# A change to a kernel

A Trainium2 kernel in Tile. Each change is traced through the code before it is run; then its result is given, and at the end why.

## The inputs

From the reference program:

~~~python
kernel_name = 'mk_decoder_preln_d4_seqx_r8_5da453'
~~~

The reference program's inputs, by name, type and shape:

~~~text
x: float32 [32, 128, 128]
ctx_1024: float32 [32, 128, 128]
mask_BxS2_ik0: int32 [32, 128]
mask_BxSxS2_fk0: float32 [32, 128, 128]
L0_attn_in_proj_w: float32 [800, 128]
L0_attn_conv_w: float32 [512, 4]
L0_attn_conv_b: float32 [512]
L0_attn_dt_bias: float32 [32]
L0_attn_A_log: float32 [32]
L0_attn_D_skip: float32 [32]
L0_attn_norm_w: float32 [256]
L0_attn_out_proj_w: float32 [128, 256]
L0_attn_ln_w: float32 [128]
L0_attn_ln_b: float32 [128]
L0_xattn_Wq1: float32 [128, 512]
L0_xattn_Wk1: float32 [128, 512]
L0_xattn_Wv1: float32 [128, 512]
L0_xattn_Wk2: float32 [128, 512]
L0_xattn_Wv2: float32 [128, 512]
L0_xattn_Wo: float32 [512, 128]
L0_xattn_bo: float32 [128]
L0_ffn_gate_w: float32 [16, 128]
L0_ffn_gate_bias: float32 [16]
L0_ffn_Wg: float32 [16, 64, 128]
L0_ffn_Wu: float32 [16, 64, 128]
L0_ffn_Wd: float32 [16, 128, 64]
L0_ffn_Ws_g: float32 [128, 128]
L0_ffn_Ws_u: float32 [128, 128]
L0_ffn_Ws_d: float32 [128, 128]
L1_attn_Wc_down: float32 [128, 64]
L1_attn_Wq_up: float32 [64, 128]
L1_attn_Wkv_up: float32 [64, 16]
L1_attn_Wc_proj: float32 [128, 128]
L1_xattn_Wq: float32 [128, 128]
L1_xattn_bq: float32 [128]
L1_xattn_Wk: float32 [128, 128]
L1_xattn_bk: float32 [128]
L1_xattn_Wv: float32 [128, 128]
L1_xattn_bv: float32 [128]
L1_xattn_Wo: float32 [128, 128]
L1_xattn_bo: float32 [128]
L1_ffn_rw1: float32 [128, 128]
L1_ffn_rb1: float32 [128]
L1_ffn_rw2: float32 [128, 8]
L1_ffn_rb2: float32 [8]
L1_ffn_ew1: float32 [8, 128, 256]
L1_ffn_eb1: float32 [8, 256]
L1_ffn_ew2: float32 [8, 256, 128]
L1_ffn_eb2: float32 [8, 128]
L2_attn_wq: float32 [128, 128]
L2_attn_bq: float32 [128]
L2_attn_wk: float32 [128, 128]
L2_attn_bk: float32 [128]
L2_attn_wv: float32 [128, 128]
L2_attn_bv: float32 [128]
L2_xattn_wq: float32 [128, 128]
L2_xattn_wk: float32 [128, 128]
L2_xattn_wv: float32 [128, 128]
L2_xattn_fc_w: float32 [128, 128]
L2_xattn_fc_b: float32 [128]
L2_xattn_rel_table: float32 [511, 16]
L2_ffn_Wr: float32 [128, 8]
L2_ffn_Wu: float32 [7, 128, 512]
L2_ffn_Wg: float32 [7, 128, 512]
L2_ffn_Wd: float32 [7, 512, 128]
L2_ffn_Wu_s: float32 [128, 512]
L2_ffn_Wg_s: float32 [128, 512]
L2_ffn_Wd_s: float32 [512, 128]
L3_attn_key_param: float32 [1, 32, 128]
L3_attn_Wq: float32 [128, 128]
L3_attn_bq: float32 [128]
L3_attn_Wk: float32 [128, 128]
L3_attn_bk: float32 [128]
L3_attn_Wv: float32 [128, 128]
L3_attn_bv: float32 [128]
L3_attn_Wo: float32 [128, 128]
L3_attn_bo: float32 [128]
L3_xattn_Wout: float32 [128, 128]
L3_xattn_bout: float32 [128]
L3_ffn_weight_q: int8 [128, 128]
L3_ffn_weight_scale: float32 [128]
L3_ffn_bias: float32 [128]
~~~

## The kernel

This version passes the check below. Parts that the changes do not touch are left out, as marked.

~~~python
from contextlib import ExitStack
import numpy as np
import concourse.bacc as bacc
import concourse.bass as bass
import concourse.tile as tile
from concourse import mybir
from concourse.bass_utils import run_bass_kernel_spmd
F32 = mybir.dt.float32
BF16 = mybir.dt.bfloat16
I32 = mybir.dt.int32
I8 = mybir.dt.int8
AF = mybir.ActivationFunctionType
# ... lines 13 to 15 left out
B, S, D = 32, 128, 128
# ... lines 17 to 19 left out
G = 8
J = 4
UNIT = 1536
EPS = 1e-5
NEG = -(2.0**99)
class Columns:
    def __init__(self):
        self.at, self.parts, self.n = {}, [], 0
    def add(self, name, a):
        a = np.asarray(a)
        assert a.ndim == 2 and a.shape[0] <= 128, (name, a.shape)
        self.at[name] = (a.shape[0], self.n, a.shape[1])
        self.parts.append(a)
        self.n += a.shape[1]
# ... lines 34 to 38 left out
    def view(self, t, name, rows=None):
        r, c, n = self.at[name]
        return t[0 : rows or r, c : c + n]
def constants():
    p = np.arange(128)
    c = Columns()
    c.add("ident", np.eye(128))
    c.add("upper", (p[:, None] <= p[None, :]) * 1.0)
    c.add("causal", np.where(p[None, :] > p[:, None], NEG, 0.0))
    c.add("ones4", np.broadcast_to(np.repeat(np.eye(4), 8, 1).reshape(1, -1), (128, 128)))
    head = p // 32 * 8 + p % 8
    c.add("spread", (head[:, None] == np.arange(256)[None, :] // 8) * (p[:, None] % 32 // 8 == 1) * 1.0)
    c.add("count", np.broadcast_to(np.arange(40), (128, 40)))
    c.add("row", p[:, None] * 1.0)
    c.add("hm16", (p[:, None] // 8 == np.arange(16)[None, :]) * 1.0)
    c.add("m4", (p[:, None] // 32 == np.arange(4)[None, :]) * 1.0)
# ... lines 55 to 57 left out
    for e in (4, 8, 16):
        i = np.arange(e)
        c.add(f"tri{e}", np.broadcast_to(((i[None, :] < i[:, None]) * 1.0).reshape(1, -1), (128, e * e)))
    c.add("ones", np.ones((128, 128)))
    c.add("nhalf", np.full((128, 4), -0.5))
# ... lines 63 to 66 left out
def by_slot(w):
    o = np.zeros((w.shape[0], 4, 4, 4, 8), np.float32)
# ... lines 69 to 71 left out
def layout(i):
    first, small, rows, wide = Columns(), Columns(), Columns(), Columns()
    w = i["L0_attn_in_proj_w"].T
    first.add("zd", np.concatenate([w[:, :256], w[:, 768:]], 1))
    first.add("xbc", w[:, 256:768])
    first.add("out", split(i["L0_attn_out_proj_w"].T))
    first.add("cw", split(i["L0_attn_conv_w"]))
    first.add("cb", split(i["L0_attn_conv_b"][:, None]))
    first.add("norm_w", split(i["L0_attn_norm_w"][:, None]))
    first.add("D", split(np.repeat(i["L0_attn_D_skip"], 8)[:, None]))
    first.add("flip", np.eye(128)[::-1])
    p, q = np.arange(128), np.arange(64)
    first.add("hm24", (p[:, None] % 8 == np.arange(8)[None, :]) * (p[:, None] % 32 < 24) * 1.0)
    first.add("upper64", (p[:, None] <= p[None, :]) * (p[:, None] // 64 == p[None, :] // 64) * 1.0)
    first.add("fold64", (p[:, None] % 64 <= q[None, :]) * 1.0)
    first.add("past64", (q[:, None] > q[None, :]) * 1.0)
    first.add("acausal", np.where(q[None, :] < p[:, None] % 64, NEG, 0.0))
    for name in ("A_log", "dt_bias", "ln_w", "ln_b"):
        wide.add("m_" + name, i["L0_attn_" + name][None])
    wide.add("gate_bias", i["L0_ffn_gate_bias"][None])
# ... lines 92 to 100 stand in the diff
    small.add("a1_k", np.tile(i["L1_attn_Wkv_up"][:, :8], (1, 16)))
    small.add("a1_v", i["L1_attn_Wkv_up"][:, 8:])
    small.add("a1_o", i["L1_attn_Wc_proj"])
    for name in ("Wq", "Wk", "Wv", "Wo"):
        w = i["L1_xattn_" + name].T
        small.add("x1_" + name, w)
        small.add("a3_" + name, i["L3_attn_" + name])
    for name in ("wq", "wk", "wv"):
        small.add("a2_" + name, i["L2_attn_" + name].T)
        w = i["L2_xattn_" + name].T
        small.add("x2_" + name, w)
    small.add("x2_fc", i["L2_xattn_fc_w"].T)
    small.add("f2_Wr", i["L2_ffn_Wr"])
    small.add("a3_kp", i["L3_attn_key_param"][0].T)
    small.add("x3_W", i["L3_xattn_Wout"].T)
    for name in ("L1_xattn_bq", "L2_attn_bq", "L2_attn_bk", "L3_attn_bq", "L3_attn_bk", "L1_ffn_rb1"):
# ... lines 117 to 123 stand in the diff
    small.add("f0_sg", i["L0_ffn_Ws_g"].T)
    small.add("f0_su", i["L0_ffn_Ws_u"].T)
    small.add("f0_sd", i["L0_ffn_Ws_d"].T)
    units = []
    def unit(*parts):
        n = sum(a.shape[1] for a in parts)
        units.append(np.concatenate([*parts, np.zeros((128, UNIT - n), np.float32)], 1))
# ... lines 131 to 135 left out
    up = i["L1_ffn_ew1"].transpose(1, 0, 2).reshape(128, 2048)
    down = split(i["L1_ffn_ew2"].reshape(2048, 128))
    unit(up[:, :1024])
    unit(up[:, 1024:], down[:, :512])
# ... lines 140 to 143 left out
    experts = np.concatenate([np.concatenate(parts, 1) for parts in experts], 0)
    return first, small, wide, rows, np.concatenate(units, 1), experts
def program(ctx, tc, cols, x, ctxt, mask, drop, dfirst, dsmall, dwide, drows, dunits, dexperts, dconst, drel, dwq, out):
    nc = tc.nc
    V, A, P, T, SY = nc.vector, nc.scalar, nc.gpsimd, nc.tensor, nc.sync
    cfirst, csmall, cwide, crows, cconst = cols
    const = ctx.enter_context(tc.tile_pool(name="const", bufs=1))
    units = ctx.enter_context(tc.tile_pool(name="units", bufs=4))
    big = ctx.enter_context(tc.tile_pool(name="big", bufs=1))
    mid = ctx.enter_context(tc.tile_pool(name="mid", bufs=1))
    sm = ctx.enter_context(tc.tile_pool(name="sm", bufs=4))
    dram = ctx.enter_context(tc.tile_pool(name="dram", bufs=1, space=bass.MemoryType.DRAM))
    pp = ctx.enter_context(tc.tile_pool(name="pp", bufs=2, space=PSUM))
    def ps(shape=(128, 512), dtype=F32):
        return pp.tile(list(shape), dtype, tag="ps", name="ps", bufs=2)
    def two(shape=(128, 2, 512)):
        return pp.tile(list(shape), F32, tag="two", name="two", bufs=2)
    def acc(shape=(128, 512)):
        return pp.tile(list(shape), F32, tag="acc", name="acc", bufs=2)
    def gbig(shape=(128, 2048), dtype=F32):
        return big.tile(list(shape), dtype, tag="gbig", name="gbig", bufs=3)
    def bbig(shape=(128, 2048)):
        return big.tile(list(shape), F32, tag="bbig", name="bbig", bufs=4)
    def gmid(shape=(128, 512), dtype=F32):
        return mid.tile(list(shape), dtype, tag="gmid", name="gmid", bufs=10)
    def bmid(shape=(128, 512)):
        return mid.tile(list(shape), F32, tag="bmid", name="bmid", bufs=5)
    def small(*shape):
        n = int(np.prod(shape))
        return sm.tile([128, *shape], F32, tag=f"s{n}", name="s", bufs=4 if n < 128 else 2)
    def mm(o, lhsT, rhs, start=True, stop=True):
        T.matmul(o, lhsT=lhsT, rhs=rhs, start=start, stop=stop)
    def flat(t):
        return t.rearrange("p a b -> p (a b)")
    def bc(ap, axis, n):
        ap = ap.unsqueeze(axis)
        shape = list(ap.shape)
        shape[axis] = n
        return ap.to_broadcast(shape)
# ... lines 183 to 191 left out
    K = {n: cconst.view(cs, n) for n in cconst.at}
    ident = K["ident"]
    xg = []
    for i in range(G):
        t = const.tile([128, J, D], F32, name=f"x{i}")
        SY.dma_start(out=t, in_=x[i * J : i * J + J].rearrange("b s d -> s b d"))
        xg.append(t)
        if i == 0:
            w0 = units.tile([128, cfirst.n], F32, tag="unit", name="w0")
# ... lines 201 to 207 left out
    W0 = {n: cfirst.view(w0, n) for n in cfirst.at}
    WW = {n: cwide.view(ww, n, 128) for n in cwide.at}
    WR = {n: crows.view(wr, n) for n in crows.at}
    W = {n: csmall.view(ws, n) for n in csmall.at}
# ... lines 212 to 214 left out
            t = units.tile([128, UNIT], F32, tag="unit", name=f"u{u}")
            SY.dma_start(out=t, in_=dunits[:, u * UNIT : (u + 1) * UNIT])
            U[u] = t
    ones1 = K["ones"][0:1, :]
# ... lines 219 to 221 left out
    identb = const.tile([128, 128], BF16, name="identb")
    V.tensor_copy(identb, ident)
# ... lines 224 to 228 left out
    ctxT = [const.tile([128, 512], F32, name=f"ctxT{i}") for i in range(G)]
    def load_ctx(i):
        t = gmid((128, J, D))
        SY.dma_start(out=t, in_=ctxt[i * J : i * J + J].rearrange("b s d -> s b d"))
        return t
    def transposed(t, o, e=None):
        p = ps()
        for j in range(J):
            T.transpose(p[:, j * 128 : (j + 1) * 128], t[:, j, :], ident)
        (e or evac)(o, p)
        return o
    def norm(src, o, by=None, by2=None):
        st, mv, rs = small(J, 6), small(J, 2), small(J)
        for j in range(J):
            V.bn_stats(st[:, j, :], src[:, j, :])
        for j in range(J):
            V.bn_aggr(mv[:, j, :], st[:, j, :])
        if by is not None:
            P.tensor_tensor(rs, mv[:, :, 1], by2, ALU.mult)
            P.tensor_scalar(rs, rs, EPS, None, ALU.add)
        else:
            P.tensor_scalar(rs, mv[:, :, 1], EPS, None, ALU.add)
        P.tensor_tensor(rs, rs, K["nhalf"], ALU.pow)
        if by is not None:
# ... lines 253 to 266 stand in the diff
    def layernorm_act(i):
        xn = mid.tile([128, J, D], F32, tag="xn", name="xn", bufs=2)
        xnT = mid.tile([128, 512], F32, tag="xnT", name="xnT", bufs=2)
        norm_act(xg[i], xn)
        transposed(xn, xnT, A.copy)
        return xnT
    def layernorm(i, xn=None, xnT=None):
        if xn is None:
            xn = mid.tile([128, J, D], F32, tag="xn", name="xn", bufs=2)
            xnT = mid.tile([128, 512], F32, tag="xnT", name="xnT", bufs=2)
        norm(xg[i], xn)
        transposed(xn, xnT, A.copy)
        return xn, xnT
    def add_x(i, p):
        V.tensor_tensor(xg[i], xg[i], p, ALU.add)
    def add_out(i, oT):
        o = bmid()
        evac(o, oT)
        p = ps((128, J, 128))
        for j in range(J):
            T.transpose(p[:, j, :], o[:, j * 128 : (j + 1) * 128], ident)
        add_x(i, p)
    def first_k(v, e, k, sel=None):
        tile_of = bmid if e < 16 else bbig
        gt, eq = tile_of((128, J, e, e)), tile_of((128, J, e, e))
        other, own = bc(v, 2, e), bc(v, 3, e)
        V.tensor_tensor(gt, other, own, ALU.is_gt)
        V.tensor_tensor(eq, other, own, ALU.is_equal)
        tri = bc(K[f"tri{e}"], 1, J).rearrange("p a (i j) -> p a i j", i=e)
        V.tensor_tensor(eq, eq, tri, ALU.mult)
        V.tensor_tensor(gt, gt, eq, ALU.add)
        rank = small(J, e)
        sel = small(J, e) if sel is None else sel
# ... lines 300 to 311 stand in the diff
        o = gmid((128, 4, 4, 4, 8))[0:m]
        P.memset(o, 0.0)
        ap = [list(a) for a in o.ap]
        V.tensor_copy(bass.AP(o.tensor, o.offset, [ap[0], [32, 4], [136, 4], [1, 8]]), w.rearrange("p (r n e) -> p r n e", r=4, n=4))
        return o.rearrange("p n r m e -> p n (r m e)")
    def expand_keys(w, src, bias=None):
        o = gbig((128, 4, 512))
        for n in range(4):
            p = ps()
            mm(p, w[:, n], src)
            if bias is not None:
# ... lines 323 to 330 left out
    def values_tile():
        o = mid.tile([128, 4, 4, 4, 8], F32, tag="val", name="val", bufs=VALS)
        P.memset(o, 0.0)
        return o
    def attention16(before, scale, extra, wo, bo):
        held, probs, outs = {}, {}, {}
        def front(n):
            i, j = n // J, n % J
            qT, keys, _ = held[i]
            cols_j = slice(j * 128, (j + 1) * 128)
            nm = small(16)
            pr = probs[n] = bbig((128, 16, 128))
            for half in range(2):
                s = two((128, 2, 4, 128))
                for r in (2 * half, 2 * half + 1):
                    rows = slice(32 * r, 32 * r + 32)
                    mm(s[:, r % 2], qT[rows, cols_j], keys[rows, :, cols_j], True, False)
                for r in (2 * half, 2 * half + 1):
                    for lhsT, rhs, last in extra(i, j, r):
                        mm(s[:, r % 2], lhsT, rhs, False, last)
                sf = s.rearrange("p r n k -> p (r n) k")
                m = nm[:, 8 * half : 8 * half + 8]
                part = pr[:, 8 * half : 8 * half + 8, :]
                V.tensor_reduce(m, sf, AX.X, ALU.max)
                V.tensor_tensor(part, sf, bc(m, 2, 128), ALU.subtract)
                A.activation(part, part, AF.Exp, scale=scale)
        def back(n):
            i, j = n // J, n % J
            values = held[i][2]
            cols_j = slice(j * 128, (j + 1) * 128)
            pr, prT = probs.pop(n), bbig((128, 16, 128))
            for r in range(4):
                t = ps((128, 4, 128))
                for k in range(4):
                    T.transpose(t[:, k, :], pr[:, 4 * r + k, :], ident)
# ... lines 366 to 380 left out
        held[0] = before(0)
        front(0)
        for n in range(1, G * J + 1):
            if n < G * J:
                front(n)
                if n % J == 3 and n // J + 1 < G:
                    held[n // J + 1] = before(n // J + 1)
            back(n - 1)
    def project(i, yT, wo, bo):
# ... lines 390 to 392 left out
        if bo is not None:
            P.tensor_tensor(xg[i], xg[i], bc(bo, 1, J), ALU.add)
        add_x(i, p)
    def linearT(w, src, bias=None, scale=1.0):
        p = ps()
        mm(p, w, src)
        o = gmid()
        if bias is not None:
# ... lines 401 to 404 left out
    def head_values(src, w, bv):
        p = ps((128, J, 4, 4, 8))
        flat_p = p.rearrange("p j r n e -> p j (r n e)")
        for j in range(J):
            mm(flat_p[:, j], src[:, j * 128 : (j + 1) * 128], w)
        tiles = []
        for j in range(J):
            v = values_tile()
            if bv is None:
# ... lines 414 to 416 left out
            tiles.append(v)
        return lambda j, r, n: flat(tiles[j][:, r, n])
    def layer0():
        na = const.tile([128, 32], F32, name="na")
        A.activation(na, WW["m_A_log"], AF.Exp)
        V.tensor_scalar(na, na, -1.0, None, ALU.mult)
        for b in range(2):
            block = W0["out"][:, b * 128 : b * 128 + 128]
            V.tensor_scalar(block, block, W0["norm_w"][:, b : b + 1], None, ALU.mult)
        V.tensor_scalar(W0["D"], W0["D"], 0.25, None, ALU.mult)
        kept = [gbig((128, 2, 1024)) for _ in range(3)]
        for t in kept[0:2]:
            P.memset(t, 0.0)
        sides = []
        for n in range(2):
            t = kept[0][:, n].rearrange("p (j s r c) -> p j s r c", j=J, s=2, r=4)
            for token, side, at in ((0, 0, 0), (64, 0, 8), (0, 1, 16)):
                one = bc(bc(ident[:, token : token + 1], 1, J), 2, 4)
                P.tensor_copy(t[:, :, side, :, at : at + 8], one.to_broadcast([128, J, 4, 8]))
            sides.append(t)
        xds = [kept[1][:, n].rearrange("p (a n m e) -> p a n m e", a=8, n=4, m=4) for n in range(2)]
        rights = [kept[2][:, n, 0:512].rearrange("p (a k) -> p a k", a=8) for n in range(2)]
# ... lines 439 to 452 stand in the diff
            o = gmid((128, J, 128))
            w = W0["cw"][:, 4 * c : 4 * c + 4]
            A.activation(o, p, AF.Identity, bias=W0["cb"][:, c : c + 1], scale=w[:, 3:4])
# ... lines 456 to 478 stand in the diff
                for j in range(J):
                    mm(p[:, j], xnT[:, j * 128 : (j + 1) * 128], W0["zd"][:, 256:288])
                V.tensor_tensor(dt, p, bc(WW["m_dt_bias"], 1, J), ALU.add)
                A.activation(dt, dt, AF.Tanh, scale=0.5)
                V.tensor_scalar(dt, dt, 0.0495, 0.0505, ALU.mult, ALU.add)
                V.tensor_tensor(dA, dt, bc(na, 1, J), ALU.mult)
                V.tensor_scalar(dt, dt, 1.0 / 16, None, ALU.mult)
                dA4 = dA.rearrange("p j (r n) -> p j r n", r=4)
                V.tensor_scalar(side[:, :, 0, :, 16:24], dA4, -1.0, None, ALU.mult)
                V.tensor_copy(side[0:64, :, 1, :, 0:8], dA4[0:64])
                V.tensor_copy(side[64:128, :, 1, :, 8:16], dA4[64:128])
                p = ps((64, J, 32))
                mm(p.rearrange("p j h -> p (j h)"), W0["past64"], dA[0:64].rearrange("p j h -> p (j h)"))
# ... lines 492 to 503 stand in the diff
            side, B, C = sides[i % 2], convs[i, 2], convs[i, 3]
            dt, dte = dts[i]
            xt, xd, xe, right = xts[n % 2], xds[n % 2], xes[n % 2], rights[n % 2]
            p = ps((128, 256))
            for c in range(2):
                T.transpose(p[:, c * 128 : (c + 1) * 128], convs[i, c][:, j, :], ident)
            A.copy(xt, p)
            P.tensor_tensor(diagonal(xd), xt.rearrange("p (a n e) -> p a n e", a=8, n=4),
                            bc(dt[:, j, :].rearrange("p (a n) -> p a n", a=8), 3, 8), ALU.mult)
            P.tensor_tensor(xe.rearrange("p (h e) -> p h e", e=8), xt[0:64].rearrange("p (h e) -> p h e", e=8),
                            bc(dte[0:64, j, :], 2, 8), ALU.mult)
            p = ps((128, 320))
            for ch in range(2):
                at = slice(64 * ch, 64 * ch + 64)
                mm(p[at, 0:64], B[:, j, at], C[:, j, at])
            mm(p[:, 64:128], B[:, j, :], C[:, j, 64:128])
            left, edge = (side[:, j, k].rearrange("p r c -> p (r c)") for k in range(2))
            mm(p[:, 128:256], left, W0["upper64"])
            mm(p[:, 256:320], edge, W0["fold64"])
            cbl = sm.tile([128, 384], F32, tag="cbl", name="cbl", bufs=2)
            A.copy(cbl[:, 0:320], p)
            A.activation(cbl[:, 320:384], p[:, 256:320], AF.Exp)
            P.tensor_tensor(right, bc(cbl[:, 256:320], 1, 8), bc(W0["hm24"], 2, 64), ALU.mult)
            m = bbig((128, 2, 16, 64))
            segs = [two((128, 2, 8, 64)) for _ in range(2)]
            for r in range(4):
                mm(segs[r // 2][:, r % 2], identb, bc(acausal, 1, 8), True, False)
            for r in range(4):
                rows = slice(32 * r, 32 * r + 24)
                mm(segs[r // 2][:, r % 2], cbl[rows, 128:256], right[rows], False, True)
            for h in range(2):
                A.activation(m[:, h], segs[h].rearrange("p r a q -> p (r a) q"), AF.Exp)
                V.tensor_tensor(m[:, h], m[:, h], bc(cbl[:, 0:64], 1, 16), ALU.mult)
            fronts[n] = xd, xe, cbl, m.rearrange("p s h q -> p (s h) q")
        def back(n):
            i, j = n // J, n % J
            xd, xe, cbl, m = fronts.pop(n)
            if j == 0:
                sums[i] = [acc((128, 2, J, 64)) for _ in range(2)]
                offs[i] = gmid((128, 2, J, 64))
            for b in range(2):
                for k in range(4):
                    for r in range(4):
                        for ch in range(2):
                            rows = slice(64 * ch, 64 * ch + 64)
# ... lines 549 to 551 left out
            for b in range(2):
                mm(p[:, 0, b], xe[:, 128 * b : 128 * b + 128], cbl[0:64, 64:128])
            for b in range(2):
                mm(p[:, 1, b], K["spread"][:, 128 * b : 128 * b + 128], cbl[:, 320:384])
            V.tensor_copy(offs[i][:, :, j], p[:, 0])
            V.tensor_tensor(offs[i][:, :, j], offs[i][:, :, j], p[:, 1], ALU.mult)
        def after(i):
            ys, sq = [], []
            for b in range(2):
                y = bmid((128, J, 128))
                for ch in (1, 0):
# ... lines 563 to 569 stand in the diff
                ys.append(y)
                sq.append(q)
            outs[i] = ys, sq
        def last(i):
            xn, (ys, sq) = norms.pop(i)[0], outs.pop(i)
# ... lines 575 to 578 left out
            for j in range(J):
                for b in range(2):
                    mm(msp[:, j : j + 1], sq[b][:, j], K["ones"][:, 0:1], b == 0, b == 1)
            rs, r2 = small(J), small(J)
            V.tensor_scalar(rs, msp, 1.0 / 256, 1e-5, ALU.mult, ALU.add)
# ... lines 584 to 607 stand in the diff
        last(G - 1)
    def layer1():
        ua, ub = U[0], U[1]
        held, probs, outs = {}, {}, {}
        def before(i):
            c_sb = load_ctx(i)
            transposed(c_sb, ctxT[i])
            xn, xnT = layernorm(i)
            qT = gbig((128, 4, 512))
            kT = [gbig((128, 2, J, 256)) for _ in range(2)]
            for c in range(4):
                block = slice(c * 128, (c + 1) * 128)
                for n, src in ((0, xnT), (1, xnT), (2, ctxT[i])):
                    p = ps()
                    mm(p, ua[:, n * 512 : (n + 1) * 512][:, block], src)
                    if n == 0:
                        evac(qT[:, c, :], p)
                    else:
                        evac(kT[c // 2][:, c % 2, :, (n - 1) * 128 : n * 128], p.rearrange("p (j k) -> p j k", j=J))
            P.tensor_tensor(xg[i], xg[i], bc(WW["x0_bo"], 1, J), ALU.add)
            held[i] = xnT, qT, kT
        def front(n):
            i, j = n // J, n % J
            _, qT, kT = held[i]
            cols_j = slice(j * 128, (j + 1) * 128)
            nm, den = small(8), small(8)
            pr = bbig((128, 8, 256))
            for c2 in range(2):
                s = two((128, 2, 2, 256))
                for c in (2 * c2, 2 * c2 + 1):
                    for half in range(2):
                        rows = slice(64 * half, 64 * half + 64)
                        mm(s[:, half, c % 2], qT[rows, c, cols_j], kT[c // 2][rows, c % 2, j, :])
                m = nm[:, 4 * c2 : 4 * c2 + 4]
                V.tensor_reduce(m, s.rearrange("p h c k -> p (h c) k"), AX.X, ALU.max)
                V.tensor_scalar(m, m, -0.125, None, ALU.mult)
                for half in range(2):
                    for k in range(2):
                        h = 4 * c2 + 2 * k + half
                        A.activation(pr[:, h, :], s[:, half, k, :], AF.Exp, bias=m[:, 2 * half + k : 2 * half + k + 1], scale=0.125,
                                     accum_out=den[:, h : h + 1])
            rec, wide_rec = small(8), bmid((128, 8, 64))
            V.reciprocal(rec, den)
            P.tensor_copy(wide_rec, bc(rec, 2, 64))
            probs[n] = pr, wide_rec
        def back(n):
            i, j = n // J, n % J
            xnT = held[i][0]
            cols_j = slice(j * 128, (j + 1) * 128)
            pr, wide_rec = probs.pop(n)
            v = [mid.tile([128, 512], F32, tag="val", name="v", bufs=VALS) for _ in range(2)]
            for k, src in ((0, xnT), (1, ctxT[i])):
                p = ps()
                mm(p, src[:, cols_j], ub[:, k * 512 : (k + 1) * 512])
                evac(v[k], p)
            prT = bbig((128, 8, 2, 128))
            for r in range(4):
                t = ps((128, 2, 2, 128))
                for k in range(4):
                    T.transpose(t[:, k // 2, k % 2, :], pr[:, 2 * r + k // 2, (k % 2) * 128 : (k % 2) * 128 + 128], ident)
                V.tensor_copy(prT[:, 2 * r : 2 * r + 2], t)
            pb = ps((128, 4, 128))
            for c in range(4):
                mm(pb[:, c], wide_rec[:, 2 * c : 2 * c + 2].rearrange("p h e -> p (h e)"), ident)
            rb = bmid((128, 4, 128))
# ... lines 673 to 681 left out
            oT = bmid((128, 4, 128))
            V.tensor_tensor(oT, po, rb, ALU.mult)
            for c in range(4):
                mm(outs[i][:, j, :], oT[:, c, :], ub[:, 1024 + c * 128 : 1152 + c * 128], c == 0, c == 3)
            if j == J - 1:
                add_x(i, outs.pop(i))
        before(0)
        front(0)
        for n in range(1, G * J + 1):
            if n < G * J:
                if n % J == 0:
                    before(n // J)
                front(n)
# ... lines 695 to 703 stand in the diff
                mm(lg[:, j, :], xnT[:, j * 128 : (j + 1) * 128], W["f0_gate"])
            sc, sf = small(J, 16), small(J, 16)
            A.activation(sc, lg, AF.Tanh, scale=0.5)
            V.tensor_scalar(sc, sc, 0.5, 0.5, ALU.mult, ALU.add)
            V.tensor_tensor(sf, sc, bc(WW["gate_bias"], 1, J), ALU.add)
# ... lines 709 to 715 left out
            V.tensor_scalar(gm, gm, 1.0, -NEG, ALU.subtract, ALU.mult)
            V.tensor_tensor(s4, s4, bc(gm.rearrange("p j g -> p (j g)"), 2, 4), ALU.add)
            sel = first_k(sf, 16, 4)
            V.tensor_tensor(sel, sel, sc, ALU.mult)
            tot = small(J)
            V.tensor_reduce(tot, sel, AX.X, ALU.add)
            V.tensor_scalar(tot, tot, 1e-20, None, ALU.add)
# ... lines 723 to 731 stand in the diff
                mm(ph, wg[:, block] if c < 8 else W["f0_sg"], xnT)
                mm(pu, wu[:, block] if c < 8 else W["f0_su"], xnT)
                h = bmid()
                A.activation(h, ph, AF.Silu)
                V.tensor_tensor(h, h, pu, ALU.mult)
                if c < 8:
# ... lines 738 to 745 stand in the diff
        def before(i):
            xn, xnT = layernorm(i)
            p = ps()
            mm(p[0:64, :], W["a1_down"], xnT)
            lat = gmid((64, 512))
            A.copy(lat, p[0:64, :])
            qT = linearT(W["a1_q"], lat)
            keys = expand_keys(wk, lat)
            v = values_tile()
            pv = ps((128, J, 8))
            for j in range(J):
                mm(pv[:, j, :], lat[:, j * 128 : (j + 1) * 128], W["a1_v"])
            V.tensor_copy(diagonal(v)[:, 0:J], bc(pv, 2, 4))
            return qT, keys, lambda j, r, n: flat(v[:, j, n])
        attention16(before, 8**-0.5, lambda i, j, r: ((identb, bc(causal, 1, 4), True),), W["a1_o"], None)
    def layer4():
        masks = {}
        wk = slots(W["x1_Wk"])
        def before(i):
            mi = gmid((128, J * S), I32)
            SY.dma_start(out=mi, in_=mask[i * J : i * J + J].rearrange("b s -> (b s)").unsqueeze(0).to_broadcast([128, J * S]))
            mb = masks[i] = gmid((128, J * S), BF16)
            V.tensor_scalar(mb, mi, 0.0, -1e20, ALU.is_equal, ALU.mult)
            xn, xnT = layernorm(i)
            qT = linearT(W["x1_Wq"], xnT, W["L1_xattn_bq"])
            keys = expand_keys(wk, ctxT[i], W["x1_bk"])
            return qT, keys, head_values(ctxT[i], W["x1_Wv"], WW["L1_xattn_bv"])
        def extra(i, j, r):
            row = slice(32 * r, 32 * r + 1)
            return ((onesb[row, :], bc(masks[i][row, j * S : (j + 1) * S], 1, 4), True),)
        attention16(before, 8**-0.5, extra, W["x1_Wo"], WW["L1_xattn_bo"])
    def layer5():
# ... lines 778 to 784 stand in the diff
            hT = gmid()
# ... lines 786 to 795 stand in the diff
            A.activation(l, l, AF.Exp)
            V.tensor_tensor(sel, sel, l, ALU.mult)
# ... lines 798 to 818 stand in the diff
        pr = bmid((128, J, 128))
        V.tensor_reduce(m, s, AX.X, ALU.max)
        V.tensor_tensor(pr, s, bc(m, 2, 128), ALU.subtract)
        A.activation(pr, pr, AF.Exp, scale=scale)
        V.tensor_reduce(rec, pr, AX.X, ALU.add)
        V.reciprocal(rec, rec)
        return pr, rec
    def layer6():
        for i in range(G):
            xn, xnT = layernorm(i)
            qT = linearT(W["a2_wq"], xnT, W["L2_attn_bq"])
            kT = linearT(W["a2_wk"], xnT, W["L2_attn_bk"])
            pa = two((128, 2, J, 128))
            pv, s = pa[:, 0], pa[:, 1]
            for j in range(J):
                cols_j = slice(j * 128, (j + 1) * 128)
                mm(pv[:, j, :], xnT[:, cols_j], W["a2_wv"], True, False)
                mm(pv[:, j, :], ones1, WR["L2_attn_bv"], False, True)
                mm(s[:, j, :], qT[:, cols_j], kT[:, cols_j])
            v = gmid((128, J, 128))
            A.copy(v, pv)
            pr, rec = softmax1(s, 128**-0.5)
            prT = bmid()
# ... lines 842 to 845 left out
            for j in range(J):
                V.scalar_tensor_tensor(xg[i][:, j, :], o[:, j, :], rec[:, j : j + 1], xg[i][:, j, :], ALU.mult, ALU.add)
    def layer7():
        rel = bbig((128, 16, 128))
        SY.dma_start(out=rel, in_=bass.AP(drel.tensor, 0, [[1, 128], [255, 16], [1, 128]]))
        rel12, rel3 = gbig((128, 2, 16, 128), BF16), const.tile([128, 16, 128], BF16, name="rel3")
        rels = [rel12[:, 0], rel12[:, 1], rel3]
        for n in range(3):
            V.tensor_copy(rels[n], rel)
            if n < 2:
                V.tensor_tensor(rel, rel, rels[n], ALU.subtract)
        wk = slots(W["x2_wk"])
        def before(i):
            xn, xnT = layernorm(i)
            qT = linearT(W["x2_wq"], xnT, scale=8**-0.5)
            keys = expand_keys(wk, ctxT[i])
            return qT, keys, head_values(ctxT[i], W["x2_wv"], None)
        attention16(before, 1.0, lambda i, j, r: [(flip, rels[n][:, 4 * r : 4 * r + 4, :], n == 2) for n in range(3)],
                    W["x2_fc"], WW["L2_xattn_fc_b"])
    def layer8():
        xs, ys = (dram.tile([TILES * TOKENS, D], F32, name=n) for n in ("xs", "ys"))
        zero = bbig()
        P.memset(zero, 0.0)
# ... lines 869 to 877 left out
        for i in range(G):
            xn, xnT = layernorm(i, xn_all[i // 4][:, i % 4], xnT_all[i // 4][:, i % 4])
            xnTs.append(xnT)
            lg = ps((128, J, 8))
# ... lines 882 to 890 left out
            sel = ssel[:, i * J : i * J + J]
# ... lines 892 to 936 left out
        for i in range(G):
            oT = acc()
            for c in range(4):
                block = slice(c * 128, (c + 1) * 128)
# ... lines 941 to 951 left out
            w = units.tile([128, UNIT], F32, tag="unit", name="we")
# ... lines 953 to 957 left out
        def up(t):
            w, xt = ins.pop(t)
            p = ps((128, TOKENS))
            for a in range(half):
                T.transpose(p[:, a * 128 : a * 128 + 128], xt[:, a], ident)
            xT = gmid((128, TOKENS))
            A.copy(xT, p)
            hs = []
            for c2 in range(2):
                pa = two((128, 2, 2, TOKENS))
                for side in range(2):
                    for c in range(2):
                        block = slice(side * 512 + (2 * c2 + c) * 128, side * 512 + (2 * c2 + c) * 128 + 128)
                        mm(pa[:, side, c], w[:, block], xT)
                h = gmid((128, 2, TOKENS))
                A.activation(h, pa[:, 1], AF.Silu)
                V.tensor_tensor(h, h, pa[:, 0], ALU.mult)
                hs.append(h)
            mids[t] = w, hs
        def down(t):
            w, hs = mids.pop(t)
# ... lines 979 to 1002 left out
    def layer9():
# ... lines 1004 to 1028 left out
        def sort(i, n):
            p, d = steps[n]
            cur, nxt = ordered[i], bbig()
# ... lines 1032 to 1043 left out
        def threshold(i, c):
            tau = small(J, 4)
            t = ps()
            for j in range(J):
                at = j * 512 + c * 128
# ... lines 1049 to 1055 left out
            part = zs[i][:, :, c * 128 : c * 128 + 128].rearrange("p j (h k) -> p j h k", k=32)
            P.tensor_tensor(part, part, bc(tau, 3, 32), ALU.subtract)
        def values(i):
# ... lines 1059 to 1069 left out
            by = yT.rearrange("p (n l) -> p l n", l=16)
# ... lines 1071 to 1101 left out
    def backwards(t):
        ap = [list(a) for a in t.ap]
        step, n = ap[-1]
# ... lines 1105 to 1141 left out
    def layer11(i):
        rnd = 1.5 * 2.0**23
        st = {}
        def first():
            st["xn"] = mid.tile([128, J, D], F32, tag="xn", name="xn", bufs=2)
            norm_act(xg[i], st["xn"])
        def second():
            xn = st["xn"]
# ... lines 1150 to 1182 left out
def kernel(**inputs):
    i = {k: np.asarray(v) for k, v in inputs.items()}
    first, small, wide, rows, units, experts = layout(i)
# ... lines 1186 to 1203 left out
    for name, a in arrays.items():
        a = np.ascontiguousarray(a)
        sent[f"in_{name}"] = a
        args.append(nc.dram_tensor(f"in_{name}", a.shape, mybir.dt.from_np(a.dtype), kind="ExternalInput").ap())
    args.append(nc.dram_tensor("out", (B, S, D), F32, kind="ExternalOutput").ap())
# ... lines 1209 to 1212 left out
~~~

## The check

Each version is built for the chip and then run in the instruction-level simulator with its race detector on. The run must end, and the outputs must be finite and agree with the reference within bounds. A version can fail by a data race, a semaphore race, a deadlock, NaN or inf, wrong values, a read of memory that it has not written, or a refusal by the build. The simulator fills memory that was never written with NaN and refuses most reads of bytes that still belong to an earlier tile. Tile gives a tile its slot at its first write; tiles of one tag take their slots in the order in which the code first writes them, while other ready work may be reordered; a deadlock over slots is found when the kernel is built.

## Change 1, to the kernel above

~~~diff
--- before.py
+++ after.py
@@ -92,9 +92,9 @@
     wide.add("qscale", i["L3_ffn_weight_scale"][None])
     wide.add("qbias", i["L3_ffn_bias"][None])
     wide.add("x0_bo", i["L0_xattn_bo"][None])
-    for name in ("L1_ffn_rb2", "L2_attn_bv", "L3_attn_bv"):
+    for name in ("L2_attn_bv", "L3_attn_bv"):
         rows.add(name, i[name][None])
-    for name in ("L1_xattn_bv", "L1_xattn_bo", "L2_xattn_fc_b", "L3_attn_bo", "L3_xattn_bout"):
+    for name in ("L1_ffn_rb2", "L1_xattn_bv", "L1_xattn_bo", "L2_xattn_fc_b", "L3_attn_bo", "L3_xattn_bout"):
         wide.add(name, i[name][None])
     small.add("a1_down", i["L1_attn_Wc_down"])
     small.add("a1_q", i["L1_attn_Wq_up"])
@@ -117,7 +117,7 @@
         small.add(name, i[name][:, None])
     small.add("x1_bk", by_slot(i["L1_xattn_bk"][None])[0].reshape(4, 128).T)
     small.add("f1_eb1", split(i["L1_ffn_eb1"].reshape(-1)[:, None]))
-    small.add("f1_eb2", i["L1_ffn_eb2"])
+    small.add("f1_eb2", np.tile(i["L1_ffn_eb2"], (3, 1)))
     small.add("f1_rw1", i["L1_ffn_rw1"])
     small.add("f1_rw2", i["L1_ffn_rw2"])
     small.add("f0_gate", i["L0_ffn_gate_w"].T)
@@ -253,14 +253,20 @@
             P.tensor_tensor(rs, rs, by, ALU.mult)
         for j in range(J):
             V.tensor_scalar(o[:, j, :], src[:, j, :], mv[:, j, 0:1], rs[:, j : j + 1], ALU.subtract, ALU.mult)
-    def norm_act(src, o):
+    def norm_act(src, o, by=None, by2=None):
         st, mv, rs, sh = small(J, 6), small(J, 2), small(J), small(J)
         for j in range(J):
             V.bn_stats(st[:, j, :], src[:, j, :])
         for j in range(J):
             V.bn_aggr(mv[:, j, :], st[:, j, :])
-        P.tensor_scalar(rs, mv[:, :, 1], EPS, None, ALU.add)
+        if by is not None:
+            V.tensor_tensor(rs, mv[:, :, 1], by2, ALU.mult)
+            V.tensor_scalar(rs, rs, EPS, None, ALU.add)
+        else:
+            V.tensor_scalar(rs, mv[:, :, 1], EPS, None, ALU.add)
         P.tensor_tensor(rs, rs, K["nhalf"], ALU.pow)
+        if by is not None:
+            V.tensor_tensor(rs, rs, by, ALU.mult)
         V.scalar_tensor_tensor(sh, mv[:, :, 0], -1.0, rs, ALU.mult, ALU.mult)
         for j in range(J):
             A.activation(o[:, j, :], src[:, j, :], AF.Identity, bias=sh[:, j : j + 1], scale=rs[:, j : j + 1])
@@ -300,12 +306,30 @@
         V.tensor_reduce(rank, gt, AX.X, ALU.add)
         V.tensor_scalar(sel, rank, k - 0.5, None, ALU.is_lt)
         return sel
-    def by_expert(cw, e):
-        p = ps()
+    def parts3(w, parts):
+        for n, part in enumerate(parts):
+            V.tensor_copy(part, w)
+            if n < 2:
+                V.tensor_tensor(w, w, part, ALU.subtract)
+    def part_tiles():
+        tiles = [sm.tile([128, J, 128], BF16, tag="cbl", name="wparts", bufs=2) for _ in range(2)]
+        for t in tiles:
+            P.memset(t, 0.0)
+        return tiles
+    def part_weights(t, cw, e):
+        parts3(cw, [t[:, :, n * e : n * e + e] for n in range(3)])
+        return t
+    def by_expert(t):
+        p = ps((128, 512), BF16)
         for j in range(J):
-            T.transpose(p[0:e, j * 128 : (j + 1) * 128], cw[:, j, :], ident)
-        o = gmid((e, 512))
-        V.tensor_copy(o, p[0:e, :])
+            T.transpose(p[:, j * 128 : (j + 1) * 128], t[:, j, :], identb)
+        o = gmid((128, 512), BF16)
+        V.tensor_copy(o, p)
+        return o
+    def picks(e):
+        f, o = small(e), mid.tile([128, e], BF16, tag="pick", name="pick", bufs=1)
+        V.tensor_tensor(f, ident[:, 0:e], ident[:, e : 2 * e], ALU.add)
+        V.tensor_tensor(o, f, ident[:, 2 * e : 3 * e], ALU.add)
         return o
     def slots(w):
         m = w.shape[0]
@@ -439,14 +463,10 @@
         xts = [kept[2][:, n, 512:768] for n in range(2)]
         xes = [kept[2][0:64, n, 768:1024] for n in range(2)]
         norms, zs, convs, dts, fronts, sums, offs, outs = {}, {}, {}, {}, {}, {}, {}, {}
-        def silu2(o, x, e):
+        def silu2(o, x):
             t = bmid((128, J, 128))
             A.activation(t, x, AF.Tanh, scale=0.5)
-            if e is V:
-                V.scalar_tensor_tensor(o, t, 1.0, x, ALU.add, ALU.mult)
-            else:
-                P.tensor_tensor(t, t, x, ALU.mult)
-                P.tensor_tensor(o, t, x, ALU.add)
+            V.scalar_tensor_tensor(o, t, 1.0, x, ALU.add, ALU.mult)
         def conv(i, c):
             p = ps((128, J, 128))
             mm(flat(p), W0["xbc"][:, c * 128 : (c + 1) * 128], norms[i][1])
@@ -456,23 +476,17 @@
             for k in range(2, -1, -1):
                 d = 3 - k
                 V.scalar_tensor_tensor(o[:, :, d:], p[:, :, 0 : 128 - d], w[:, k : k + 1], o[:, :, d:], ALU.mult, ALU.add)
-            silu2(o, o, V)
+            silu2(o, o)
             convs[i, c] = o
         def before(i, step):
             if step == 0:
                 xn, xnT = (mid.tile([128, *shape], F32, tag=n, name=n, bufs=2) for n, shape in (("xn", (J, D)), ("xnT", (512,))))
-                norm(xg[i], xn)
+                norm_act(xg[i], xn)
                 norms[i] = xn, xnT
                 return
             xn, xnT = norms[i]
             if step == 1:
                 transposed(xn, xnT, A.copy)
-                conv(i, 2)
-                conv(i, 3)
-            if step == 2:
-                conv(i, 0)
-                conv(i, 1)
-            if step == 3:
                 side = sides[i % 2]
                 dt, dte, dA = (sm.tile([128, J, 32], F32, tag=n, name=n, bufs=k) for n, k in (("dt", 2), ("dte", 2), ("dA", 1)))
                 p = ps((128, J, 32))
@@ -492,12 +506,16 @@
                 A.activation(dte[0:64], p, AF.Exp)
                 V.tensor_tensor(dte[0:64], dte[0:64], dt[0:64], ALU.mult)
                 dts[i] = dt, dte
+            if step in (2, 3):
+                for c in ((2, 3), (0, 1))[step - 2]:
+                    conv(i, c)
+            if step == 4:
                 zs[i] = []
                 for b in range(2):
                     p, z = ps(), mid.tile([128, J, 128], F32, tag="val", name="z", bufs=VALS)
                     mm(p, W0["zd"][:, b * 128 : b * 128 + 128], xnT)
                     A.copy(flat(z), p)
-                    silu2(z, z, P)
+                    silu2(z, z)
                     zs[i].append(z)
         def front(n):
             i, j = n // J, n % J
@@ -563,7 +581,7 @@
                     at = slice(64 * ch, 64 * ch + 64)
                     V.scalar_tensor_tensor(y[:, :, at], convs[i, b][:, :, at], W0["D"][:, b : b + 1], sums[i][ch][:, b], ALU.mult, ALU.add)
                     if ch == 1:
-                        P.tensor_tensor(y[:, :, at], y[:, :, at], offs[i][:, b], ALU.add)
+                        V.tensor_tensor(y[:, :, at], y[:, :, at], offs[i][:, b], ALU.add)
                 V.tensor_tensor(y, y, zs[i][b], ALU.mult)
                 q = bmid((128, J, 128))
                 A.activation(q, y, AF.Square)
@@ -584,24 +602,24 @@
             V.reciprocal(r2, rs)
             P.tensor_tensor(rs, rs, K["nhalf"], ALU.pow)
             ln = bmid((128, J, 128))
-            norm(op, ln, rs, r2)
-            P.tensor_tensor(ln, ln, bc(WW["m_ln_w"], 1, J), ALU.mult)
-            P.tensor_tensor(ln, ln, bc(WW["m_ln_b"], 1, J), ALU.add)
+            norm_act(op, ln, rs, r2)
+            V.tensor_tensor(ln, ln, bc(WW["m_ln_w"], 1, J), ALU.mult)
+            V.tensor_tensor(ln, ln, bc(WW["m_ln_b"], 1, J), ALU.add)
             P.tensor_tensor(xn, xn, ln, ALU.add)
             P.tensor_tensor(xg[i], xg[i], xn, ALU.add)
-        for step in range(4):
+        for step in range(5):
             before(0, step)
         front(0)
         for n in range(G * J):
             i, j = n // J, n % J
-            if j == 0 and i + 1 < G:
-                before(i + 1, 0)
             if n + 1 < G * J:
                 front(n + 1)
             if j == 0 and i > 0:
                 last(i - 1)
+            if j == 0 and i + 1 < G:
+                before(i + 1, 0)
             back(n)
-            if j < 3 and i + 1 < G:
+            if i + 1 < G:
                 before(i + 1, j + 1)
             if j == J - 1:
                 after(i)
@@ -695,9 +713,10 @@
             back(n - 1)
     def layer2():
         wg, wu, wd = U[2], U[3], U[4]
-        pick = gbig((16, 16, 64))
-        V.tensor_copy(pick, bc(ident[0:16, 0:16], 2, 64))
-        for i in range(G):
+        wparts = part_tiles()
+        pick = gmid((128, 16, 64), BF16)
+        V.tensor_copy(pick, bc(picks(16), 2, 64))
+        def front(i):
             xn, xnT = layernorm(i)
             lg = ps((128, J, 16))
             for j in range(J):
@@ -723,9 +742,14 @@
             V.reciprocal(tot, tot)
             V.tensor_scalar(tot, tot, 2.5, None, ALU.mult)
             V.tensor_tensor(sel, sel, bc(tot, 2, 16), ALU.mult)
-            cwT = by_expert(sel, 16)
+            P.tensor_tensor(xg[i], xg[i], xn, ALU.add)
+            return xnT, part_weights(wparts[i % 2], sel, 16)
+        ahead = front(0)
+        cwT = by_expert(ahead[1])
+        for i in range(G):
+            xnT = ahead[0]
             oT = acc()
-            for c in range(9):
+            def up(c):
                 block = slice(c * 128, (c + 1) * 128)
                 pa = two()
                 ph, pu = pa[:, 0], pa[:, 1]
@@ -738,8 +762,17 @@
                     pw = ps()
                     mm(pw, flat(pick[:, 2 * c : 2 * c + 2, :]), cwT)
                     V.tensor_tensor(h, h, pw, ALU.mult)
+                return h
+            h = up(0)
+            for c in range(9):
+                block = slice(c * 128, (c + 1) * 128)
+                nxt = up(c + 1) if c < 8 else None
                 mm(oT, wd[:, block] if c < 8 else W["f0_sd"], h, c == 0, c == 8)
-            P.tensor_tensor(xg[i], xg[i], xn, ALU.add)
+                h = nxt
+                if c == 0 and i + 1 < G:
+                    ahead = front(i + 1)
+            if i + 1 < G:
+                cwT = by_expert(ahead[1])
             add_out(i, oT)
     def layer3():
         wk = slots(W["a1_k"])
@@ -778,7 +811,14 @@
         ups = [U[5][:, e * 128 : (e + 1) * 128] for e in range(8)] + [U[6][:, e * 128 : (e + 1) * 128] for e in range(8)]
         downs = [U[6][:, 1024 + e * 128 : 1152 + e * 128] for e in range(4)]
         downs += [U[7][:, e * 128 : (e + 1) * 128] for e in range(12)]
-        for i in range(G):
+        wparts = part_tiles()
+        pick = picks(8)
+        eb2 = W["f1_eb2"]
+        eb2_rest, eb2_parts = bmid((128, 128)), gmid((128, 3, 128), BF16)
+        P.memset(eb2_rest, 0.0)
+        V.tensor_copy(eb2_rest[0:24, :], eb2)
+        parts3(eb2_rest, [eb2_parts[:, n] for n in range(3)])
+        def front(i):
             xn, xnT = layernorm(i)
             p = ps()
             mm(p, W["f1_rw1"], xnT)
@@ -786,10 +826,9 @@
             A.activation(hT, p, AF.Silu, bias=W["L1_ffn_rb1"])
             lg = ps((128, J, 8))
             for j in range(J):
-                mm(lg[:, j, :], hT[:, j * 128 : (j + 1) * 128], W["f1_rw2"], True, False)
-                mm(lg[:, j, :], ones1, WR["L1_ffn_rb2"], False, True)
+                mm(lg[:, j, :], hT[:, j * 128 : (j + 1) * 128], W["f1_rw2"])
             l, m = small(J, 8), small(J)
-            V.tensor_copy(l, lg)
+            V.tensor_tensor(l, lg, bc(WW["L1_ffn_rb2"], 1, J), ALU.add)
             sel = first_k(l, 8, 2)
             V.tensor_reduce(m, l, AX.X, ALU.max)
             V.tensor_tensor(l, l, bc(m, 2, 8), ALU.subtract)
@@ -798,21 +837,38 @@
             V.tensor_reduce(m, sel, AX.X, ALU.add)
             V.reciprocal(m, m)
             V.tensor_tensor(sel, sel, bc(m, 2, 8), ALU.mult)
-            wT = by_expert(sel, 8)
+            P.tensor_tensor(xg[i], xg[i], xn, ALU.add)
+            return xnT, part_weights(wparts[i % 2], sel, 8)
+        ahead = front(0)
+        wT = by_expert(ahead[1])
+        for i in range(G):
+            xnT = ahead[0]
             oT = acc()
-            for e in range(8):
+            def up(e):
                 pw = ps()
-                mm(pw, bc(ident[0:8, e], 1, 128), wT)
+                mm(pw, bc(pick[:, e], 1, 128), wT)
                 pa = two()
+                hs = []
                 for c in range(2 * e, 2 * e + 2):
                     ph = pa[:, c % 2]
                     mm(ph, ups[c], xnT)
                     h = bmid()
                     A.activation(h, ph, AF.Silu, bias=W["f1_eb1"][:, c : c + 1])
                     V.tensor_tensor(h, h, pw, ALU.mult)
-                    mm(oT, downs[c], h, c == 0, False)
-            mm(oT, W["f1_eb2"], wT, False, True)
-            P.tensor_tensor(xg[i], xg[i], xn, ALU.add)
+                    hs.append(h)
+                return hs
+            hs = up(0)
+            for e in range(8):
+                nxt = up(e + 1) if e < 7 else None
+                for k in range(2):
+                    mm(oT, downs[2 * e + k], hs[k], e == 0 and k == 0, False)
+                hs = nxt
+                if e == 0 and i + 1 < G:
+                    ahead = front(i + 1)
+            for n in range(3):
+                mm(oT, eb2_parts[:, n], wT, False, n == 2)
+            if i + 1 < G:
+                wT = by_expert(ahead[1])
             add_out(i, oT)
     def softmax1(s, scale):
         m, rec = small(J), small(J)
~~~

### Trace

1. Hunks in order.
- Lines 92/117: `L1_ffn_rb2` moves from `rows` to `wide` (8 columns). `f1_eb2` becomes 24 rows, same columns.
- `norm_act` gains `by, by2`; the epsilon add goes from P to V.
- `by_expert` is rewritten; `parts3`, `part_tiles` (tag `cbl`), `part_weights` and `picks` (new tag `pick`, bufs 1) are added.
- layer0: `silu2` is V only; `before` uses `norm_act`; steps regroup into five; one add in `after` goes to V; `last` uses `norm_act(op, ln, rs, r2)`; the loop order changes.
- layer2: `pick` moves from gbig to gmid in BF16; `front`/`up` pipeline the loop.
- layer5: the same pipeline, the bias rb2 is added on V, and eb2 is split into three BF16 parts.

2. Does any reader still use `WR["L1_ffn_rb2"]`? Its printed use, `mm(lg[:, j, :], ones1, WR["L1_ffn_rb2"], ...)`, is removed. The new `V.tensor_tensor(l, lg, bc(WW["L1_ffn_rb2"], 1, J), ALU.add)` takes `cwide.view(ww, n, 128)`, [128,8] broadcast to [128,4,8]. Only `lg` is in PSUM, and the Trainium skill allows VectorE one PSUM tensor input. `wide` grows by 32 bytes per partition, and `rows` shrinks by as much.

3. Arithmetic of `norm_act` with `by`. rs = (var*by2+EPS)^-0.5 * by; sh = -mean*rs; o = src*rs+sh. That equals the former (src-mean)*rs. Slots of tag s4 (bufs 4) in `last`: outer rs, r2, inner rs, sh. Four are live at most, and r2 and outer rs are read for the last time before `V.scalar_tensor_tensor(sh, ...)` writes sh. `op` is read by A instead of V; ScalarE may read PSUM, and Tile orders same-bank access. The lines allocating `op` are left out.

4. `silu2`: (t+1)*x is the same as t*x+x. In place with o = x, t is finished first by a tracked dependency. Values agree.

5. layer0 steps. The prologue runs before(0, 0..4): norm, transpose with dt, conv 2/3, conv 0/1, z. Trip n=0 (i=0, j=0): front(1), before(1,0), back(0), before(1,1). n=1: front(2), back(1), before(1,2). n=2: front(3), back(2), before(1,3). n=3: front(4) needs `convs[1, *]` and `dts[1]`; all were made at n=0..2. Then back(3), before(1,4) gives zs[1], and after(0) uses zs[0]. Middle, n=4: front(5), last(0), before(2,0). Last, n=31: no front, back(31), i+1<G is false, after(7), then last(7). Every key exists before use.

6. Does writing `side` two trips earlier overwrite live data? At n=4i, before(i+1,1) writes sides[(i+1)%2], last read by front(4i-1), which the code issues at trip 4i-2. It is earlier in program order, and Tile tracks the write after read. dt/dte (bufs 2): groups i and i+1 are live, and group i-1 was finished by front(4i-1). dA lives only inside the step. No overlap remains.

7. Other rotating tags in layer0. xn (bufs 2): last(i-1) now precedes before(i+1,0), so xn(i-1) is released before xn(i+1) is written; two are live. xnT: xnT(i) is read last by step 4 at n=4i-1, before xnT(i+1) is written. gmid: convs 4+4 plus offs 1 is nine of ten from the printed lines. bmid: ys 2, sq 2 and ln 1 make five of five; step 4's `t` ends before after(i) starts, and front takes no bmid. val: four z tiles at most at n=4i+3, as when the old step ran at j=2; VALS is left out. Every tile of these tags is released by instructions earlier in the code than the next claimant.

8. `part_tiles`: 4*128 BF16 is 1024 bytes in tag cbl, whose largest tile is 1536 bytes. layer0's cbl tiles are done. `P.memset(t, 0.0)` covers all of it, so columns beyond 3e are zero. layer5 creates and clears its own pair, so layer2's columns 24..47 cannot leak into e=8.

9. `by_expert`: `T.transpose(..., t[:, j, :], identb)` writes BF16 to a BF16 PSUM tile, input dtype equal to output. The skill's PSUM page says 2-byte transposes write pairs as words: here unit step, 128 elements, starts at multiples of 256 bytes, so each lands in place. All 512 columns and 128 rows are written before `V.tensor_copy(o, p)`.

10. `picks(e)`: row p, column k is 1 where p = k, e+k or 2e+k. With t holding part n at columns n*e+k, the product pick.T @ cwT adds the three parts, which together carry the fp32 weight. For e=16, `pick[:, 2*c:2*c+2, :]` is [128,2,64], flattened to 128 columns; c=7 takes 14:16. For e=8, `bc(pick[:, e], 1, 128)` is [128,128]. Both operands are BF16 with 128 contraction rows, and unused rows are zero on both sides.

11. eb2: `P.memset(eb2_rest, 0.0)`, then rows 0:24 receive the tiled bias. Is a factor of three introduced? wT row 8m+k holds part m of w, and each eb2 row 8m+k holds the same eb2[k]; summing over m gives w once, and over n gives eb2 once. Correct. The three matmuls run before `wT = by_expert(ahead[1])`, so they use the current i. `stop` falls on n == 2, and start was at e == 0, k == 0.

12. Late-bound closures. `up` reads xnT and cwT/wT. `ahead = front(i+1)` at c == 0 rebinds only `ahead`; xnT changes at the next loop head and cwT after the loop. i=0: up(0), up(1), down 0, front(1), up(2)... all see group 0. i=7: no front, no new cwT. wparts[i%2]: front(i+2) writes after by_expert(i) has read. The residual add still precedes add_out(i), and each group is independent. Sound.

13. Slots in the pipelines. layer5 bmid: two h plus two next is four; at front(i+1) two h plus first_k's gt/eq is four of five. layer2: one or two h, with first_k(16) in bbig; lines 709 to 715 are left out, so their bmid use on top of one held h is unseen. xnT: i and i+1, two of two. gmid: pick or eb2_parts stays held while others turn over; slots come from a free pool, as rel12 already requires in layer7 against eight keys tiles in three gbig slots. PSUM: oT is in acc, ps tiles are transient and two tiles are transient. s64: sc, sf, rank, sel are four of four, all ended inside front.

14. Legality. `parts3` mixes F32 and BF16 inputs as tensor_tensor with F32 output; picks writes BF16 in SBUF, so the PSUM narrow-write rule is not met. P touches only SBUF in the new lines. All paired V inputs start at partition 0.

15. Weighing. No fault was found in the printed lines. The riskiest new access is layer5's split weight through one shared wT, closed by the zeroing in `part_tiles` and by `for n in range(3): mm(oT, eb2_parts[:, n], wT, False, n == 2)` standing before wT is rebound. The residual risk is slot pressure in left-out lines. The forecast is a pass.

Verdict before the run: it passes the check (chance of passing: 86 in 100).

### Result

The version passed the check. It also gave the right result on a Trainium2 chip.

## Why change 1 passed

A near version deadlocked:

~~~text
DeadlockException: Deadlock detected!
Tile xn_808 (needed by I-825, InstActivation from kernel.py::272) is waiting for a slot of tag 'xn' (without tag= or offset=, a tile's tag is its name) of pool 'mid' (bufs=2); all of that tag's slots are held by xn_150, xn_282.
Tile u3_129 (needed by I-130, InstDMACopy from kernel.py::216) is waiting for a slot of tag 'unit' of pool 'units' (bufs=4); all of that tag's slots are held by u0_123, u1_125, u2_127, w0_79.
Tile s_886 (needed by I-896, InstTensorTensor from kernel.py::263) is waiting for a slot of tag 's4' of pool 'sm' (bufs=4); all of that tag's slots are held by s_812, s_813, s_878, s_879.
[cut]
~~~

From that version to this one:

~~~diff
--- before.py
+++ after.py
@@ -613,10 +613,10 @@
         for n in range(G * J):
             i, j = n // J, n % J
-            if j == 0 and i + 1 < G:
-                before(i + 1, 0)
             if n + 1 < G * J:
                 front(n + 1)
             if j == 0 and i > 0:
                 last(i - 1)
+            if j == 0 and i + 1 < G:
+                before(i + 1, 0)
             back(n)
             if i + 1 < G:
~~~

The tightest place is `last(i - 1)` against `before(i + 1, 0)`. Tag `xn` has `bufs=2`, and `last` is what releases the older `xn`. The passing loop issues `last(i - 1)` first, so the two `xn` slots suffice.

The near version issued `before(i + 1, 0)` first. Its message closes a cycle. `xn_808`, needed by the `A.activation` in `norm_act`, waits for `xn_150` or `xn_282`. The older one, likely `xn_150`, is freed only when `last` finishes. `s_886`, first written by `V.tensor_tensor(rs, mv[:, :, 1], by2, ALU.mult)` inside `last`, waits on tag `s4`, `bufs=4`. Its slots are held by `s_812`, `s_813` (likely `rs` and `sh` of the blocked `before`) and `s_878`, `s_879` (likely the outer `rs`, `r2`). `u3_129` waits behind `w0_79`, which layer0 still uses.

The kernel before the change had that order too, but `norm` takes one `small(J)`: 1 + 2 + 1 = 4. `norm_act` adds `sh`: 2 + 2 + 2 = 6.

The deciding rule, slots claimed at first write in code order per tag, comes from the check's text; the message shows its two waits, and the links between them are read from the code.

The trace in hindsight. No step that the verdict rests on proved to be false, but step 3's "`op` is read by A instead of V" is half wrong: `V.bn_stats` in `norm_act` still reads `op` on V, and only the final scaling read moved to A. Step 7 decided it: "last(i-1) now precedes before(i+1,0), so xn(i-1) is released before xn(i+1) is written". Step 3 counted the four `s4` slots inside `last` alone; the two that `before` holds, which complete the near version's cycle, were not added, and step 15 ranked the layer5 weights as riskier.

The pass settles the doubts that rested on left-out lines: the allocation of `op` (step 3), `VALS` (step 7) and the `bmid` use in layer2 (step 13).

To carry over. When a helper inside a software-pipelined Tile loop gains a small tile, add up that tag over all calls that can be open together, and check that the call releasing a rotating buffer is issued before the call that claims its next slot.
